# A change to a kernel

A Trainium2 kernel in Tile for eight cores. Each change is traced through the code before it is run; then its result is given, and at the end why.

## The inputs

From the reference program:

~~~python
kernel_name = 'mk_flamingo_gated_d1_seqx_r4_00dab9'
~~~

The reference program's inputs, by name, type and shape, before any split over the cores:

~~~text
x: bfloat16 [4, 512, 512]
ctx_512: bfloat16 [4, 512, 128]
g_xattn: bfloat16 [1]
g_ffn: bfloat16 [1]
L0_xattn_Wq: bfloat16 [512, 512]
L0_xattn_Wkv_expand: bfloat16 [1024, 128]
L0_xattn_Wout: bfloat16 [512, 512]
L0_ffn_w_gating: bfloat16 [2, 512, 2048]
L0_ffn_w_linear: bfloat16 [2048, 512]
~~~

## The kernel

This version passes the check below.

~~~python
import numpy as np
import ml_dtypes
import concourse.tile as tile
import concourse.bass as bass
from concourse import mybir
from concourse.masks import make_identity
from concourse.libnrt import ArmIdentity
from concourse.kernels.custom_comms.operand import get_peer_info
ALL = ("core_a", "core_b", "hbm")
BF = mybir.dt.bfloat16
F32 = mybir.dt.float32
U16 = mybir.dt.uint16
I32 = mybir.dt.int32
ALU = mybir.AluOpType
ACT = mybir.ActivationFunctionType
POOL = mybir.EngineType.Pool
SCALE = float(1.0 / np.sqrt(np.float32(32.0)))
EPS = 1e-5
MIN16 = 1.5 * 2.0 ** -6
def input_shard_spec():
    return {
        "x": (("core_a", "core_b"), None, None),
        "ctx_512": (("core_a", "core_b"), None, None),
        "L0_ffn_w_gating": (None, None, ALL),
        "L0_ffn_w_linear": (ALL, None),
    }
def quant_bf16(nc, tmp, out, in_, shape, tag):
    t = tmp.tile([128] + shape, U16, name="qt" + tag)
    m = tmp.tile([128] + shape, BF, name="qm" + tag)
    r = tmp.tile([128] + shape, BF, name="qr" + tag)
    nc.vector.tensor_scalar(out=t[:], in0=in_.bitcast(U16), scalar1=0x7F80, scalar2=0x40,
                            op0=ALU.bitwise_and, op1=ALU.bitwise_or)
    nc.vector.tensor_scalar(out=m[:], in0=t[:].bitcast(BF), scalar1=MIN16, scalar2=16.0,
                            op0=ALU.max, op1=ALU.mult)
    nc.vector.tensor_tensor(out=r[:], in0=in_, in1=m[:], op=ALU.add)
    nc.vector.tensor_tensor(out=out, in0=r[:], in1=m[:], op=ALU.subtract)
def kernel(tc, ins, outs):
    nc = tc.nc
    x, ctx = ins["x"], ins["ctx_512"]
    wq, wkv, wout = ins["L0_xattn_Wq"], ins["L0_xattn_Wkv_expand"], ins["L0_xattn_Wout"]
    wg, wl = ins["L0_ffn_w_gating"], ins["L0_ffn_w_linear"]
    gx, gf = ins["g_xattn"], ins["g_ffn"]
    out = outs[0]
    groups = [list(range(8))]
    pid = nc.sync.partition_id()
    par = nc.sync.snap(pid % 2)
    tri = (np.arange(128)[:, None] <= (2 * np.arange(64)[None, :] + np.arange(2)[:, None, None]))
    mask_d = nc.inline_tensor(np.concatenate([tri, tri], axis=2).astype(ml_dtypes.bfloat16), name="mask_tri")
    with (
        tc.sbuf_pool(name="const", bufs=1) as const,
        tc.sbuf_pool(name="work", bufs=2) as work,
        tc.sbuf_pool(name="qtmp", bufs=2) as qtmp,
        tc.sbuf_pool(name="ffn", bufs=3) as ffn,
        tc.sbuf_pool(name="qts", bufs=4) as qts,
        tc.psum_pool(name="ps_t", bufs=2) as ps_t,
        tc.psum_pool(name="ps_a", bufs=2) as ps_a,
        tc.psum_pool(name="ps_s", bufs=2) as ps_s,
        tc.manual_schedule(engines={mybir.EngineType.PE, mybir.EngineType.Activation, mybir.EngineType.DVE}),
    ):
        ctx_sb = const.tile([128, 4, 128], BF, name="ctx_sb")
        nc.scalar.dma_start(out=ctx_sb[:], in_=ctx[0].rearrange("(p k) f -> p k f", p=128))
        wkv_sb = const.tile([128, 8, 128], BF, name="wkv_sb")
        nc.scalar.dma_start(out=wkv_sb[:], in_=wkv.rearrange("(p k) f -> p k f", p=128))
        x_sb = const.tile([128, 2, 512], BF, name="x_sb")
        xv = x[0].rearrange("(b p two) d -> p b two d", p=128, two=2)
        nc.sync.dma_start(out=x_sb[:], in_=xv[:, :, bass.ds(par, 1), :].rearrange("p b o d -> p b (o d)"))
        wq_sb = const.tile([128, 4, 512], BF, name="wq_sb")
        for k in range(0, 4, 2):
            nc.sync.dma_start(out=wq_sb[:, k:k + 2], in_=wq.rearrange("(k p) f -> p k f", p=128)[:, k:k + 2])
        wg_sb = const.tile([128, 2, 4, 256], BF, name="wg_sb")
        for g in range(2):
            nc.sync.dma_start(out=wg_sb[:, g], in_=wg[g].rearrange("(k p) f -> p k f", p=128))
        mask = const.tile([128, 128], BF, name="mask")
        nc.sync.dma_start(out=mask[:], in_=mask_d[bass.ds(par, 1)].rearrange("o p c -> p (o c)"))
        wout_sb = const.tile([128, 4, 512], BF, name="wout_sb")
        nc.sync.dma_start(out=wout_sb[:], in_=wout.rearrange("(k p) f -> p k f", p=128))
        wl_sb = const.tile([128, 2, 512], BF, name="wl_sb")
        nc.sync.dma_start(out=wl_sb[:], in_=wl.rearrange("(k p) f -> p k f", p=128))
        g_sb = const.tile([128, 2], BF, name="g_sb")
        nc.sync.dma_start(out=g_sb[:, 0:1], in_=gx.rearrange("(o a) -> o a", o=1).to_broadcast((128, 1)))
        nc.sync.dma_start(out=g_sb[:, 1:2], in_=gf.rearrange("(o a) -> o a", o=1).to_broadcast((128, 1)))
        warm = const.tile([128, 512], BF, name="warm")
        nc.vector.memset(warm[:], 0.0)
        neghalf = const.tile([128, 1], F32, name="neghalf")
        nc.gpsimd.memset(neghalf[:], -0.5)
        ident = const.tile([128, 128], BF, name="ident")
        make_identity(nc, ident[:])
        qpad = const.tile([128, 4, 4, 256], BF, name="qpad")
        for g in range(4):
            nc.gpsimd.memset(qpad[:, g].bitcast(F32), 0.0)
        v1 = const.tile([128, 4, 16, 33], BF, name="v1")
        nc.gpsimd.memset(v1[:, :, :, 32:33], 1.0)
        P = [const.tile([128, 16, 256], BF, name="P0"), const.tile([128, 16, 512], BF, name="P1")]
        for b in range(2):
            nc.gpsimd.memset(P[b][:, :, 0:64].bitcast(F32), 0.0)
        warm_e = const.tile([128, 1], F32, name="warm_e")
        nc.scalar.activation(out=warm_e[:], in_=warm[:, 0:1], func=ACT.Exp)
        th = const.tile([128, 2], F32, name="th")
        pw = ps_a.tile([128, 512], F32, name="pa")
        for i in range(7):
            nc.tensor.matmul(pw[:], lhsT=warm[:, 0:128], rhs=warm[:], start=True, stop=True)
        def transposes(srcs):
            pt = ps_t.tile([128, 1024], BF, name="pt")
            for i, s in enumerate(srcs):
                nc.tensor.transpose(pt[:, i * 128:(i + 1) * 128], s, ident[:])
            return pt
        def layernorm_stats(src, name):
            st = work.tile([128, 6], F32, name=name + "st")
            mv = work.tile([128, 2], F32, name=name + "mv")
            rstd = work.tile([128, 1], F32, name=name + "rs")
            nc.vector.bn_stats(out=st[:], in_=src)
            nc.vector.bn_aggr(out=mv[:], in_=st[:])
            ve = work.tile([128, 1], F32, name=name + "ve")
            nc.vector.tensor_scalar(out=ve[:], in0=mv[:, 1:2], scalar1=EPS, scalar2=None, op0=ALU.add)
            nc.gpsimd.tensor_tensor(out=rstd[:], in0=ve[:], in1=neghalf[:], op=ALU.pow)
            return mv[:, 0:1], rstd[:]
        kT = const.tile([128, 4, 512], BF, name="kT")
        wqT = const.tile([128, 4, 512], BF, name="wqT")
        woutT = const.tile([128, 4, 512], BF, name="woutT")
        xnT = const.tile([128, 4, 256], BF, name="xnT")
        ctxT = const.tile([128, 512], BF, name="ctxT")
        wkvT = const.tile([128, 1024], BF, name="wkvT")
        def kproj(g):
            pk = ps_a.tile([128, 512], F32, name="pa")
            nc.tensor.matmul(pk[:], lhsT=wkvT[:, g * 128:(g + 1) * 128], rhs=ctxT[:], start=True, stop=True)
            nc.scalar.copy(out=kT[:, g, :], in_=pk[:])
        def vproj(k):
            pv = ps_a.tile([128, 512], F32, name="pa")
            nc.tensor.matmul(pv[:], lhsT=ctxT[:, k * 128:(k + 1) * 128], rhs=wkvT[:, 512:1024], start=True, stop=True)
            nc.scalar.copy(out=v1[:, k, :, 0:32], in_=pv[:].rearrange("p (h d) -> p h d", d=32))
        def wT(dst, src, g, copy):
            pt = transposes([src[:, g, i * 128:(i + 1) * 128] for i in range(4)])
            copy(out=dst[:, :, g * 128:(g + 1) * 128], in_=pt[:, :512].rearrange("p (i o) -> p i o", i=4))
        def wT2(dst, src, i, copy):
            pt = transposes([src[:, o, (i + j) * 128:(i + j + 1) * 128] for j in range(2) for o in range(4)])
            copy(out=dst[:, i:i + 2, :].rearrange("p i o -> p (i o)"), in_=pt[:])
        def qproj(g):
            pq = ps_a.tile([128, 512], F32, name="pa")
            for i in range(4):
                nc.tensor.matmul(pq[:, :256], lhsT=wqT[:, i, g * 128:(g + 1) * 128], rhs=xnT[:, i, :],
                                 start=(i == 0), stop=(i == 3))
            qT = qts.tile([128, 256], BF, name="qT")
            nc.scalar.copy(out=qT[:], in_=pq[:, :256])
            return qT
        def qpads(g, qT):
            for h in range(4):
                rows = slice(32 * h, 32 * h + 32)
                nc.vector.tensor_copy(out=qpad[rows, g, h, :], in_=qT[rows, :])
        def mask_mul(dst, n):
            nc.vector.tensor_tensor(out=dst[:, :, 64:192], in0=dst[:, :, 64:192],
                                    in1=mask[:].unsqueeze(1).to_broadcast((128, n, 128)), op=ALU.mult)
        def scores0(g):
            s = ps_s.tile([128, 1024], F32, name="s")
            for h in range(4):
                o = (h // 2) * 512 + (h % 2) * 192
                nc.tensor.matmul(s[:, o:o + 64], lhsT=kT[:, g, 128:256], rhs=qpad[:, g, h, 64:128],
                                 start=True, stop=True)
                nc.tensor.matmul(s[:, o + 64:o + 192], lhsT=kT[:, g, 0:128], rhs=qpad[:, g, h, 0:128],
                                 start=True, stop=True)
            dst = P[0][:, 4 * g:4 * g + 4]
            nc.scalar.activation(
                out=dst[:, :, 64:256].rearrange("p (b h) c -> p b h c", b=2),
                in_=s[:].rearrange("p (b c) -> p b c", b=2)[:, :, :384].rearrange("p b (h c) -> p b h c", h=2),
                func=ACT.Exp, scale=SCALE)
        def mask0(g):
            mask_mul(P[0][:, 4 * g:4 * g + 4], 4)
        def scores1(i):
            g, hp = i // 2, i % 2
            s = ps_s.tile([128, 1024], F32, name="s")
            for j in range(2):
                h, o = 2 * hp + j, 512 * j
                for kb, c, q0, n in ((3, 0, 192, 64), (2, 64, 128, 128), (1, 192, 128, 128), (0, 320, 128, 128)):
                    nc.tensor.matmul(s[:, o + c:o + c + n], lhsT=kT[:, g, kb * 128:(kb + 1) * 128],
                                     rhs=qpad[:, g, h, q0:q0 + n], start=True, stop=True)
            nc.scalar.activation(out=P[1][:, 2 * i:2 * i + 2, 64:512],
                                 in_=s[:].rearrange("p (b c) -> p b c", b=2)[:, :, :448], func=ACT.Exp, scale=SCALE)
        def mask1(i):
            mask_mul(P[1][:, 2 * i:2 * i + 2], 2)
        at = [const.tile([128, 16, 32], BF, name=f"at{b}") for b in range(2)]
        rec = const.tile([128, 2, 16], F32, name="rec")
        def av(b, half):
            n = 2 * b + 2
            po = ps_a.tile([128, 512], F32, name="pa")
            pov = po[:, :264].rearrange("p (h c) -> p h c", c=33)
            for h8 in range(8):
                hh = half * 8 + h8
                for j in range(n):
                    nc.tensor.matmul(pov[:, h8, :], lhsT=P[b][:, hh, j * 128:(j + 1) * 128],
                                     rhs=v1[:, n - 1 - j, hh, :], start=(j == 0), stop=(j == n - 1))
            rc = rec[:, b, half * 8:half * 8 + 8]
            nc.vector.reciprocal(out=rc.unsqueeze(2), in_=pov[:, :, 32:33])
            nc.vector.tensor_tensor(out=at[b][:, half * 8:half * 8 + 8, :], in0=pov[:, :, 0:32],
                                    in1=rc.unsqueeze(2).to_broadcast((128, 8, 32)), op=ALU.mult)
        attnT = const.tile([128, 2, 512], BF, name="attnT")
        x1 = const.tile([128, 2, 512], F32, name="x1")
        xqT = const.tile([128, 2, 512], BF, name="xqT")
        xqs = {}
        def at_transpose(b, half):
            atf = at[b][:].rearrange("p h d -> p (h d)")
            pt = transposes([atf[:, i * 128:(i + 1) * 128] for i in (2 * half, 2 * half + 1)])
            nc.vector.tensor_copy(out=attnT[:, b, half * 256:half * 256 + 256], in_=pt[:, :256])
        pas = {}
        def outproj(b, half):
            if half == 0:
                pas[b] = ps_a.tile([128, 512], F32, name="pa")
            for i in (2 * half, 2 * half + 1):
                nc.tensor.matmul(pas[b][:], lhsT=attnT[:, b, i * 128:(i + 1) * 128],
                                 rhs=woutT[:, i, :], start=(i == 0), stop=(i == 3))
            if half == 1:
                nc.vector.scalar_tensor_tensor(out=x1[:, b, :], in0=pas[b][:], scalar=th[:, 0:1],
                                               in1=x_sb[:, b, :], op0=ALU.mult, op1=ALU.add)
                xqs[b] = layernorm_stats(x1[:, b, :], "l2")
        def round_x(b):
            mean, rstd = xqs[b]
            xn = work.tile([128, 512], F32, name="xn2")
            t = work.tile([128, 512], I32, name="x2t")
            m = work.tile([128, 512], F32, name="x2m")
            r = work.tile([128, 512], F32, name="x2r")
            xq = work.tile([128, 512], BF, name="xq")
            H = [slice(0, 256), slice(256, 512)]
            for cs in H:
                nc.vector.tensor_scalar(out=xn[:, cs], in0=x1[:, b, cs], scalar1=mean, scalar2=rstd,
                                        op0=ALU.subtract, op1=ALU.mult)
            for cs in H:
                nc.vector.tensor_scalar(out=t[:, cs], in0=xn[:, cs].bitcast(I32), scalar1=0x7F800000,
                                        scalar2=0x00400000, op0=ALU.bitwise_and, op1=ALU.bitwise_or)
            for cs in H:
                nc.vector.tensor_scalar(out=m[:, cs], in0=t[:, cs].bitcast(F32), scalar1=MIN16, scalar2=2.0 ** 20,
                                        op0=ALU.max, op1=ALU.mult)
            for cs in H:
                nc.vector.tensor_tensor(out=r[:, cs], in0=xn[:, cs], in1=m[:, cs], op=ALU.add)
            for cs in H:
                nc.vector.tensor_tensor(out=xq[:, cs], in0=r[:, cs], in1=m[:, cs], op=ALU.subtract)
            xqs[b] = xq
        def xq_transpose(b):
            xq = xqs[b]
            pt = transposes([xq[:, i * 128:(i + 1) * 128] for i in range(4)])
            nc.vector.tensor_copy(out=xqT[:, b, :], in_=pt[:, :512])
        wgq = [const.tile([128, 2, 4, 128], BF, name=f"wgq{h}") for h in range(2)]
        wlq = const.tile([128, 1024], BF, name="wlq")
        wga = [const.tile([128, 8, 1024], BF, name=f"wga{h}") for h in range(2)]
        wla = const.tile([128, 8, 1024], BF, name="wla")
        def quant_wg(h, g):
            quant_bf16(nc, qtmp, wgq[h][:, g], wg_sb[:, g, :, h * 128:(h + 1) * 128], [4, 128], "w")
        def quant_wl(i):
            quant_bf16(nc, qtmp, wlq[:, i * 512:(i + 1) * 512].rearrange("p (k f) -> p k f", k=4),
                       wl_sb[:, i, :].rearrange("p (k f) -> p k f", k=4), [4, 128], "w")
        pt = transposes([ctx_sb[:, k, :] for k in range(4)])
        nc.vector.tensor_copy(out=ctxT[:].rearrange("f (p k) -> f p k", k=4),
                              in_=pt[:, :512].rearrange("f (k p) -> f p k", k=4))
        pt = transposes([wkv_sb[:, k, :] for k in range(8)])
        wkvTv = wkvT[:].rearrange("f (p k) -> f p k", k=8)
        ptv = pt[:].rearrange("f (k p) -> f p k", k=8)
        nc.scalar.copy(out=wkvTv[:, 0:64, :], in_=ptv[:, 0:64, :])
        kproj(0)
        kproj(1)
        stats = [layernorm_stats(x_sb[:, b, :], "l1") for b in range(2)]
        xns = []
        for b in range(2):
            xn = work.tile([128, 512], BF, name="xn")
            nc.vector.tensor_scalar(out=xn[:], in0=x_sb[:, b, :], scalar1=stats[b][0], scalar2=stats[b][1],
                                    op0=ALU.subtract, op1=ALU.mult)
            xns.append(xn)
        def xn_transpose(b):
            pt = transposes([xns[b][:, i * 128:(i + 1) * 128] for i in range(4)])
            nc.vector.tensor_copy(out=xnT[:, :, b * 128:(b + 1) * 128],
                                  in_=pt[:, :512].rearrange("p (i c) -> p i c", i=4))
        nc.scalar.copy(out=wkvTv[:, 64:128, :], in_=ptv[:, 64:128, :])
        xn_transpose(0)
        kproj(2)
        wT(wqT, wq_sb, 0, nc.scalar.copy)
        xn_transpose(1)
        kproj(3)
        wT(wqT, wq_sb, 1, nc.vector.tensor_copy)
        qt0 = qproj(0)
        quant_wg(0, 0)
        wT(wqT, wq_sb, 2, nc.scalar.copy)
        qt1 = qproj(1)
        qpads(0, qt0)
        wT(wqT, wq_sb, 3, nc.vector.tensor_copy)
        qt2 = qproj(2)
        scores0(0)
        qpads(1, qt1)
        qt3 = qproj(3)
        scores0(1)
        quant_wg(0, 1)
        vproj(0)
        qpads(2, qt2)
        mask0(0)
        scores0(2)
        vproj(1)
        qpads(3, qt3)
        mask0(1)
        scores0(3)
        wT2(woutT, wout_sb, 0, nc.vector.tensor_copy)
        av(0, 0)
        mask0(2)
        scores1(0)
        wT2(woutT, wout_sb, 2, nc.vector.tensor_copy)
        at_transpose(0, 0)
        nc.scalar.activation(out=th[:], in_=g_sb[:], func=ACT.Tanh)
        scores1(1)
        mask0(3)
        av(0, 1)
        outproj(0, 0)
        scores1(2)
        quant_wg(1, 0)
        scores1(3)
        at_transpose(0, 1)
        outproj(0, 1)
        scores1(4)
        mask1(0)
        mask1(1)
        mask1(2)
        round_x(0)
        scores1(5)
        mask1(3)
        vproj(2)
        vproj(3)
        av(1, 0)
        scores1(6)
        scores1(7)
        xq_transpose(0)
        quant_wg(1, 1)
        mask1(4)
        mask1(5)
        mask1(6)
        mask1(7)
        quant_wl(0)
        quant_wl(1)
        with tc.collective(replica_groups=groups, shared_outs=[wga[0][:], wga[1][:], wla[:]], sems=3) as cc:
            srcs = [wgq[0][:].rearrange("p g k f -> p (g k f)"), wgq[1][:].rearrange("p g k f -> p (g k f)"), wlq[:]]
            dsts = [wga[0], wga[1], wla]
            incs = []
            for i in range(3):
                incs.append(cc.remote_dma_broadcast_einops(dsts[i][:], srcs[i], remote_sem=cc.sems[i],
                                                           repeat="R p f -> S p R f"))
            for i in range(3):
                cc.wait_inc(cc.sems[i], incs[i], acquire=[dsts[i][:]])
        aq = [const.tile([128, 16, 128], BF, name=f"aq{b}") for b in range(2)]
        class Gate:
            def __init__(self, b, u):
                self.b, self.h, self.rr = b, u // 2, u % 2
                self.s = ps_s.tile([128, 1024], F32, name="s")
            def mm(self, *js):
                for j in js:
                    w = wga[self.h][:, 4 * self.rr + j, :].rearrange("p (g k f) -> p g k f", g=2, k=4)
                    for g in range(2):
                        o = g * 512 + j * 128
                        for k in range(4):
                            nc.tensor.matmul(self.s[:, o:o + 128], lhsT=w[:, g, k, :],
                                             rhs=xqT[:, self.b, k * 128:(k + 1) * 128],
                                             start=(k == 0), stop=(k == 3))
                return self
            def gelu(self):
                ge = work.tile([128, 512], BF, name="ge")
                nc.scalar.activation(out=ge[:], in_=self.s[:, 0:512], func=ACT.Gelu_apprx_tanh)
                self.a = ffn.tile([128, 512], BF, name="a")
                nc.vector.tensor_tensor(out=self.a[:], in0=self.s[:, 512:1024], in1=ge[:], op=ALU.mult)
                return self
            def quant(self):
                c = 8 * self.h + 4 * self.rr
                quant_bf16(nc, qtmp, aq[self.b][:, c:c + 4, :].rearrange("p c t -> p (c t)"), self.a[:], [512], "a")
        o_sb = [const.tile([128, 512], BF, name=f"o{b}") for b in range(2)]
        def down(b, c0, n):
            py = ps_a.tile([128, 512], F32, name="pa")
            for c in range(16):
                h, r = c // 8, c % 8
                nc.tensor.matmul(py[:, :n], lhsT=aq[b][:, c, :],
                                 rhs=wla[:, r, h * 512 + c0:h * 512 + c0 + n], start=(c == 0), stop=(c == 15))
            nc.vector.scalar_tensor_tensor(out=o_sb[b][:, c0:c0 + n], in0=py[:, :n], scalar=th[:, 1:2],
                                           in1=x1[:, b, c0:c0 + n], op0=ALU.mult, op1=ALU.add)
        u0 = Gate(0, 0).mm(0)
        av(1, 1)
        u0.mm(1)
        at_transpose(1, 0)
        at_transpose(1, 1)
        u0.mm(2, 3)
        outproj(1, 0)
        outproj(1, 1)
        u0.gelu()
        u1 = Gate(0, 1).mm(0, 1, 2, 3).gelu()
        round_x(1)
        u0.quant()
        u1.quant()
        u2 = Gate(0, 2).mm(0, 1)
        xq_transpose(1)
        u2.mm(2, 3).gelu().quant()
        Gate(0, 3).mm(0, 1, 2, 3).gelu().quant()
        for u in range(4):
            Gate(1, u).mm(0, 1, 2, 3).gelu().quant()
        PIECES = [(0, 0, 512), (1, 0, 256), (1, 256, 256)]
        for b, c0, n in PIECES:
            down(b, c0, n)
        recv = [const.tile([128, 4, 2, n], BF, name=f"recv{i}") for i, (b, c0, n) in enumerate(PIECES)]
        outv = out.rearrange("b (k p two) d -> p b k two d", p=128, two=2)
        with tc.collective(replica_groups=groups, shared_outs=[r[:] for r in recv], sems=len(PIECES)) as cc:
            for i, (b, c0, n) in enumerate(PIECES):
                for arm in tc.SwitchCoreId([POOL], n=128):
                    rank = arm.logical % 8
                    dst = next(a for a in map(lambda k: ArmIdentity(k, n=128), range(128))
                               if a.logical == arm.logical - rank)
                    if rank == 0:
                        if i == 0:
                            cc.wait_entry_barrier(synchronizes=[r[:] for r in recv])
                        total = 0
                        for k in range(128):
                            a = ArmIdentity(k, n=128)
                            if a.logical // 8 == arm.logical // 8 and a.logical != arm.logical:
                                total += get_peer_info(a.pa, arm.pa).peer_dma_mask.bit_count()
                        cc.wait_inc(cc.sems[i], total, acquire=[recv[i][:]])
                    else:
                        info = get_peer_info(arm.pa, dst.pa)
                        cc.remote_dma(recv[i][:, rank // 2, rank % 2, :], o_sb[b][:, c0:c0 + n],
                                      remote_sem=cc.sems[i], pid=dst.pa.pnc, routing_id=dst.pa.rid,
                                      dma_engine_mask=info.peer_dma_mask)
                cs = slice(c0, c0 + n)
                with tc.If(pid == 0):
                    nc.sync.dma_start(out=outv[:, 0, b, 0, cs], in_=o_sb[b][:, cs])
                    nc.sync.dma_start(out=outv[:, 0, b, 1, cs], in_=recv[i][:, 0, 1, :])
                    for bb in range(1, 4):
                        nc.sync.dma_start(out=outv[:, bb, b, :, cs], in_=recv[i][:, bb, :, :])
~~~

## The check

Each version is built for the chip and then run in the instruction-level simulator with its race detector on. The run must end, and the outputs must be finite and agree with the reference within bounds. A version can fail by a data race, a semaphore race, a deadlock, NaN or inf, wrong values, a read of memory that it has not written, or a refusal by the build. The simulator fills memory that was never written with NaN and refuses most reads of bytes that still belong to an earlier tile. Tile gives a tile its slot at its first write; tiles of one tag take their slots in the order in which the code first writes them, while other ready work may be reordered; a deadlock over slots is found when the kernel is built.

## Change 1, to the kernel above

~~~diff
--- before.py
+++ after.py
@@ -24,16 +24,27 @@
         "L0_ffn_w_gating": (None, None, ALL),
         "L0_ffn_w_linear": (ALL, None),
     }
-def quant_bf16(nc, tmp, out, in_, shape, tag):
-    t = tmp.tile([128] + shape, U16, name="qt" + tag)
-    m = tmp.tile([128] + shape, BF, name="qm" + tag)
-    r = tmp.tile([128] + shape, BF, name="qr" + tag)
-    nc.vector.tensor_scalar(out=t[:], in0=in_.bitcast(U16), scalar1=0x7F80, scalar2=0x40,
-                            op0=ALU.bitwise_and, op1=ALU.bitwise_or)
-    nc.vector.tensor_scalar(out=m[:], in0=t[:].bitcast(BF), scalar1=MIN16, scalar2=16.0,
-                            op0=ALU.max, op1=ALU.mult)
-    nc.vector.tensor_tensor(out=r[:], in0=in_, in1=m[:], op=ALU.add)
-    nc.vector.tensor_tensor(out=out, in0=r[:], in1=m[:], op=ALU.subtract)
+class Quant:
+    def __init__(self, nc, tmp, out, in_, shape, tag, eng=None):
+        self.nc, self.out, self.in_, self.eng = nc, out, in_, eng or nc.vector
+        self.t = tmp.tile([128] + shape, U16, name="qt" + tag)
+        self.m = tmp.tile([128] + shape, BF, name="qm" + tag)
+        self.r = tmp.tile([128] + shape, BF, name="qr" + tag)
+        self.k = 0
+    def step(self, n=1):
+        for _ in range(n):
+            if self.k == 0:
+                self.nc.vector.tensor_scalar(out=self.t[:], in0=self.in_.bitcast(U16), scalar1=0x7F80, scalar2=0x40,
+                                             op0=ALU.bitwise_and, op1=ALU.bitwise_or)
+            elif self.k == 1:
+                self.nc.vector.tensor_scalar(out=self.m[:], in0=self.t[:].bitcast(BF), scalar1=MIN16, scalar2=16.0,
+                                             op0=ALU.max, op1=ALU.mult)
+            elif self.k == 2:
+                self.eng.tensor_tensor(out=self.r[:], in0=self.in_, in1=self.m[:], op=ALU.add)
+            elif self.k == 3:
+                self.eng.tensor_tensor(out=self.out, in0=self.r[:], in1=self.m[:], op=ALU.subtract)
+            self.k += 1
+        return self
 def kernel(tc, ins, outs):
     nc = tc.nc
     x, ctx = ins["x"], ins["ctx_512"]
@@ -59,14 +70,16 @@
     ):
         ctx_sb = const.tile([128, 4, 128], BF, name="ctx_sb")
         nc.scalar.dma_start(out=ctx_sb[:], in_=ctx[0].rearrange("(p k) f -> p k f", p=128))
-        wkv_sb = const.tile([128, 8, 128], BF, name="wkv_sb")
-        nc.scalar.dma_start(out=wkv_sb[:], in_=wkv.rearrange("(p k) f -> p k f", p=128))
+        wq_sb = const.tile([128, 4, 512], BF, name="wq_sb")
+        wqv = wq.rearrange("(k p) f -> p k f", p=128)
+        nc.scalar.dma_start(out=wq_sb[:, 0:2], in_=wqv[:, 0:2])
         x_sb = const.tile([128, 2, 512], BF, name="x_sb")
         xv = x[0].rearrange("(b p two) d -> p b two d", p=128, two=2)
-        nc.sync.dma_start(out=x_sb[:], in_=xv[:, :, bass.ds(par, 1), :].rearrange("p b o d -> p b (o d)"))
-        wq_sb = const.tile([128, 4, 512], BF, name="wq_sb")
-        for k in range(0, 4, 2):
-            nc.sync.dma_start(out=wq_sb[:, k:k + 2], in_=wq.rearrange("(k p) f -> p k f", p=128)[:, k:k + 2])
+        wkv_sb = const.tile([128, 8, 128], BF, name="wkv_sb")
+        nc.sync.dma_start(out=x_sb[:, 0, :], in_=xv[:, 0, bass.ds(par, 1), :].rearrange("p o d -> p (o d)"))
+        nc.sync.dma_start(out=wkv_sb[:], in_=wkv.rearrange("(p k) f -> p k f", p=128))
+        nc.sync.dma_start(out=x_sb[:, 1, :], in_=xv[:, 1, bass.ds(par, 1), :].rearrange("p o d -> p (o d)"))
+        nc.sync.dma_start(out=wq_sb[:, 2:4], in_=wqv[:, 2:4])
         wg_sb = const.tile([128, 2, 4, 256], BF, name="wg_sb")
         for g in range(2):
             nc.sync.dma_start(out=wg_sb[:, g], in_=wg[g].rearrange("(k p) f -> p k f", p=128))
@@ -96,9 +109,10 @@
         warm_e = const.tile([128, 1], F32, name="warm_e")
         nc.scalar.activation(out=warm_e[:], in_=warm[:, 0:1], func=ACT.Exp)
         th = const.tile([128, 2], F32, name="th")
-        pw = ps_a.tile([128, 512], F32, name="pa")
-        for i in range(7):
-            nc.tensor.matmul(pw[:], lhsT=warm[:, 0:128], rhs=warm[:], start=True, stop=True)
+        pw = ps_s.tile([128, 1024], F32, name="s")
+        def fill(n):
+            for _ in range(n):
+                nc.tensor.matmul(pw[:, 0:512], lhsT=warm[:, 0:128], rhs=warm[:], start=True, stop=True)
         def transposes(srcs):
             pt = ps_t.tile([128, 1024], BF, name="pt")
             for i, s in enumerate(srcs):
@@ -134,18 +148,21 @@
         def wT2(dst, src, i, copy):
             pt = transposes([src[:, o, (i + j) * 128:(i + j + 1) * 128] for j in range(2) for o in range(4)])
             copy(out=dst[:, i:i + 2, :].rearrange("p i o -> p (i o)"), in_=pt[:])
-        def qproj(g):
+        def qproj(b, gs):
+            n = len(gs)
             pq = ps_a.tile([128, 512], F32, name="pa")
-            for i in range(4):
-                nc.tensor.matmul(pq[:, :256], lhsT=wqT[:, i, g * 128:(g + 1) * 128], rhs=xnT[:, i, :],
-                                 start=(i == 0), stop=(i == 3))
-            qT = qts.tile([128, 256], BF, name="qT")
-            nc.scalar.copy(out=qT[:], in_=pq[:, :256])
+            for j, g in enumerate(gs):
+                for i in range(4):
+                    nc.tensor.matmul(pq[:, j * 128:(j + 1) * 128], lhsT=wqT[:, i, g * 128:(g + 1) * 128],
+                                     rhs=xnT[:, i, b * 128:(b + 1) * 128], start=(i == 0), stop=(i == 3))
+            qT = qts.tile([128, 4, 128], BF, name="qT")
+            nc.scalar.copy(out=qT[:, :n].rearrange("p g q -> p (g q)"), in_=pq[:, :n * 128])
             return qT
-        def qpads(g, qT):
+        def qpads(b, gs, qT):
             for h in range(4):
                 rows = slice(32 * h, 32 * h + 32)
-                nc.vector.tensor_copy(out=qpad[rows, g, h, :], in_=qT[rows, :])
+                nc.vector.tensor_copy(out=qpad[rows, gs[0]:gs[-1] + 1, h, b * 128:(b + 1) * 128],
+                                      in_=qT[rows, :len(gs)])
         def mask_mul(dst, n):
             nc.vector.tensor_tensor(out=dst[:, :, 64:192], in0=dst[:, :, 64:192],
                                     in1=mask[:].unsqueeze(1).to_broadcast((128, n, 128)), op=ALU.mult)
@@ -241,93 +258,92 @@
         wga = [const.tile([128, 8, 1024], BF, name=f"wga{h}") for h in range(2)]
         wla = const.tile([128, 8, 1024], BF, name="wla")
         def quant_wg(h, g):
-            quant_bf16(nc, qtmp, wgq[h][:, g], wg_sb[:, g, :, h * 128:(h + 1) * 128], [4, 128], "w")
+            return Quant(nc, qtmp, wgq[h][:, g], wg_sb[:, g, :, h * 128:(h + 1) * 128], [4, 128], "w")
         def quant_wl(i):
-            quant_bf16(nc, qtmp, wlq[:, i * 512:(i + 1) * 512].rearrange("p (k f) -> p k f", k=4),
-                       wl_sb[:, i, :].rearrange("p (k f) -> p k f", k=4), [4, 128], "w")
+            return Quant(nc, qtmp, wlq[:, i * 512:(i + 1) * 512].rearrange("p (k f) -> p k f", k=4),
+                         wl_sb[:, i, :].rearrange("p (k f) -> p k f", k=4), [4, 128], "l", nc.gpsimd)
+        def xn_transpose(b, xn):
+            pt = transposes([xn[:, i * 128:(i + 1) * 128] for i in range(4)])
+            nc.vector.tensor_copy(out=xnT[:, :, b * 128:(b + 1) * 128],
+                                  in_=pt[:, :512].rearrange("p (i c) -> p i c", i=4))
+        def normed(b, st):
+            xn = work.tile([128, 512], BF, name="xn")
+            nc.vector.tensor_scalar(out=xn[:], in0=x_sb[:, b, :], scalar1=st[0], scalar2=st[1],
+                                    op0=ALU.subtract, op1=ALU.mult)
+            return xn
+        fill(5)
         pt = transposes([ctx_sb[:, k, :] for k in range(4)])
         nc.vector.tensor_copy(out=ctxT[:].rearrange("f (p k) -> f p k", k=4),
                               in_=pt[:, :512].rearrange("f (k p) -> f p k", k=4))
+        wT(wqT, wq_sb, 0, nc.scalar.copy)
+        wT(wqT, wq_sb, 1, nc.scalar.copy)
+        st0 = layernorm_stats(x_sb[:, 0, :], "l1")
+        fill(2)
         pt = transposes([wkv_sb[:, k, :] for k in range(8)])
         wkvTv = wkvT[:].rearrange("f (p k) -> f p k", k=8)
         ptv = pt[:].rearrange("f (k p) -> f p k", k=8)
         nc.scalar.copy(out=wkvTv[:, 0:64, :], in_=ptv[:, 0:64, :])
+        st1 = layernorm_stats(x_sb[:, 1, :], "l1")
+        xn0 = normed(0, st0)
+        fill(2)
         kproj(0)
+        xn_transpose(0, xn0)
         kproj(1)
-        stats = [layernorm_stats(x_sb[:, b, :], "l1") for b in range(2)]
-        xns = []
-        for b in range(2):
-            xn = work.tile([128, 512], BF, name="xn")
-            nc.vector.tensor_scalar(out=xn[:], in0=x_sb[:, b, :], scalar1=stats[b][0], scalar2=stats[b][1],
-                                    op0=ALU.subtract, op1=ALU.mult)
-            xns.append(xn)
-        def xn_transpose(b):
-            pt = transposes([xns[b][:, i * 128:(i + 1) * 128] for i in range(4)])
-            nc.vector.tensor_copy(out=xnT[:, :, b * 128:(b + 1) * 128],
-                                  in_=pt[:, :512].rearrange("p (i c) -> p i c", i=4))
+        qt01 = qproj(0, (0, 1))
+        xn1 = normed(1, st1)
         nc.scalar.copy(out=wkvTv[:, 64:128, :], in_=ptv[:, 64:128, :])
-        xn_transpose(0)
+        wT(wqT, wq_sb, 2, nc.vector.tensor_copy)
+        qpads(0, (0, 1), qt01)
+        wT(wqT, wq_sb, 3, nc.scalar.copy)
+        scores0(0)
+        xn_transpose(1, xn1)
+        qt23 = qproj(0, (2, 3))
+        scores0(1)
         kproj(2)
-        wT(wqT, wq_sb, 0, nc.scalar.copy)
-        xn_transpose(1)
+        q00 = quant_wg(0, 0).step(2)
+        qpads(0, (2, 3), qt23)
+        mask0(0)
         kproj(3)
-        wT(wqT, wq_sb, 1, nc.vector.tensor_copy)
-        qt0 = qproj(0)
-        quant_wg(0, 0)
-        wT(wqT, wq_sb, 2, nc.scalar.copy)
-        qt1 = qproj(1)
-        qpads(0, qt0)
-        wT(wqT, wq_sb, 3, nc.vector.tensor_copy)
-        qt2 = qproj(2)
-        scores0(0)
-        qpads(1, qt1)
-        qt3 = qproj(3)
-        scores0(1)
-        quant_wg(0, 1)
+        q00.step(2)
+        qt1 = qproj(1, (0, 1, 2, 3))
+        scores0(2)
+        q01 = quant_wg(0, 1).step(2)
+        mask0(1)
         vproj(0)
-        qpads(2, qt2)
-        mask0(0)
-        scores0(2)
+        scores0(3)
         vproj(1)
-        qpads(3, qt3)
-        mask0(1)
-        scores0(3)
-        wT2(woutT, wout_sb, 0, nc.vector.tensor_copy)
+        q01.step(2)
+        qpads(1, (0, 1, 2, 3), qt1)
         av(0, 0)
+        wT2(woutT, wout_sb, 0, nc.scalar.copy)
         mask0(2)
         scores1(0)
+        at_transpose(0, 0)
+        mask0(3)
         wT2(woutT, wout_sb, 2, nc.vector.tensor_copy)
-        at_transpose(0, 0)
+        scores1(1)
         nc.scalar.activation(out=th[:], in_=g_sb[:], func=ACT.Tanh)
-        scores1(1)
-        mask0(3)
         av(0, 1)
         outproj(0, 0)
         scores1(2)
-        quant_wg(1, 0)
+        at_transpose(0, 1)
+        q10 = quant_wg(1, 0).step(2)
         scores1(3)
-        at_transpose(0, 1)
         outproj(0, 1)
+        q10.step(2)
+        q11 = quant_wg(1, 1).step(1)
         scores1(4)
-        mask1(0)
-        mask1(1)
-        mask1(2)
         round_x(0)
-        scores1(5)
-        mask1(3)
         vproj(2)
         vproj(3)
-        av(1, 0)
+        scores1(5)
         scores1(6)
         scores1(7)
         xq_transpose(0)
-        quant_wg(1, 1)
-        mask1(4)
-        mask1(5)
-        mask1(6)
-        mask1(7)
-        quant_wl(0)
-        quant_wl(1)
+        q11.step(3)
+        for i in range(8):
+            mask1(i)
+        ql = [quant_wl(i).step(4) for i in range(2)]
         with tc.collective(replica_groups=groups, shared_outs=[wga[0][:], wga[1][:], wla[:]], sems=3) as cc:
             srcs = [wgq[0][:].rearrange("p g k f -> p (g k f)"), wgq[1][:].rearrange("p g k f -> p (g k f)"), wlq[:]]
             dsts = [wga[0], wga[1], wla]
@@ -360,7 +376,7 @@
                 return self
             def quant(self):
                 c = 8 * self.h + 4 * self.rr
-                quant_bf16(nc, qtmp, aq[self.b][:, c:c + 4, :].rearrange("p c t -> p (c t)"), self.a[:], [512], "a")
+                Quant(nc, qtmp, aq[self.b][:, c:c + 4, :].rearrange("p c t -> p (c t)"), self.a[:], [512], "a").step(4)
         o_sb = [const.tile([128, 512], BF, name=f"o{b}") for b in range(2)]
         def down(b, c0, n):
             py = ps_a.tile([128, 512], F32, name="pa")
@@ -370,16 +386,18 @@
                                  rhs=wla[:, r, h * 512 + c0:h * 512 + c0 + n], start=(c == 0), stop=(c == 15))
             nc.vector.scalar_tensor_tensor(out=o_sb[b][:, c0:c0 + n], in0=py[:, :n], scalar=th[:, 1:2],
                                            in1=x1[:, b, c0:c0 + n], op0=ALU.mult, op1=ALU.add)
-        u0 = Gate(0, 0).mm(0)
+        u0 = Gate(0, 0).mm(0, 1)
+        av(1, 0)
+        u0.mm(2, 3)
         av(1, 1)
-        u0.mm(1)
+        u1 = Gate(0, 1).mm(0)
         at_transpose(1, 0)
         at_transpose(1, 1)
-        u0.mm(2, 3)
+        u0.gelu()
+        u1.mm(1, 2)
         outproj(1, 0)
         outproj(1, 1)
-        u0.gelu()
-        u1 = Gate(0, 1).mm(0, 1, 2, 3).gelu()
+        u1.mm(3).gelu()
         round_x(1)
         u0.quant()
         u1.quant()
~~~

### Trace

1. Hunks in order.
 - `quant_bf16` becomes class `Quant`: four steps, tiles `qt/qm/qr`+tag, optional engine for steps 2 and 3.
 - Loads: `wq_sb` is split over the scalar and sync queues, `x_sb` into two halves, `wkv_sb` moves to sync.
 - `pw` moves from `ps_a` tag `pa` to `ps_s` tag `s`, used by `fill(n)`.
 - `qproj(b, gs)` and `qpads(b, gs, qT)`: `qT` is now [128,4,128], in pool `qts` with bufs=4.
 - `quant_wl` uses tag `"l"` and `nc.gpsimd`. `xn_transpose` and `normed` are rewritten, and the main schedule is reordered.
 - `Gate.quant` calls `.step(4)`. `av(1, 0)` moves behind the weight collective, and the u0/u1 matmuls are interleaved differently.

2. Loads. `xv[:, 0, bass.ds(par, 1), :]` is [128,1,512], rearranged `p o d -> p (o d)` to [128,512], which matches `x_sb[:, 0, :]`. The second half is alike. `wqv[:, 0:2]` and `wqv[:, 2:4]` together cover all four k. `wT(wqT, wq_sb, 0/1)` reads the scalar-queue half and `wT(..., 2/3)` the sync half. Tile orders each read behind its DMA, and every byte has a writer.

3. PSUM slots. `ps_t` has 2 banks, `ps_a` 2, `ps_s` 2 tiles of 4 KiB = 4 banks: eight as before. Does `pw` block tag `s`? Its last access is the third `fill(2)`, before `kproj(0)`. `scores0(0)` takes the other slot, and `scores0(1)` takes the slot of `pw`, long released. `pw[:, 0:512]` is one bank, 512 fp32.

4. Tag `pt`: #1 ctx, #2 and #3 wT 0/1, #4 wkv, #5 `xn_transpose(0)`, #6 wT 2. Tile #4 lives until `nc.scalar.copy(out=wkvTv[:, 64:128, :], ...)`. Between its two copies only #5 is needed, and #3 was copied out earlier on ACT. Tile #6 is first written after the second copy in code order. No cycle.

5. Tag `pa`: the order is kproj0, kproj1, qproj(0,(0,1)), and ACT drains them in that order. `pas[0]` lives from `outproj(0, 0)` to `outproj(0, 1)`. Between them stand `scores1(2)`, `at_transpose`, `quant_wg` and `scores1(3)`, none of which takes `pa`. Closed.

6. Accumulation in `qproj`: for `qproj(1, (0,1,2,3))`, j=0 writes columns 0:128 with i=0..3, then j=1 writes 128:256, up to j=3 at 384:512. Each `start` clears the written bits of the whole bank, as the Trainium skill's PSUM page says, but not the data. Earlier groups are finished by then, and nothing accumulates onto them again. Sums hold.

7. Are the q values in place before the scores? `qproj(0,(0,1))` reads `wqT[:, i, 0:256]` (wT 0/1 issued) and `xnT[:, i, 0:128]` (`xn_transpose(0)`). `qpads(0,(0,1))` writes `qpad[rows, 0:2, h, 0:128]` from `qT[rows, :2]`, both [32,2,128]. `scores0(0)` reads `qpad[:, 0, h, 64:128]` and `0:128`: only the b=0 half, with zeros off the head's rows from the memset. `scores0(1)` follows `kproj(1)`. `scores0(2)` follows `kproj(2)` and `qpads(0,(2,3))`, and `scores0(3)` follows `kproj(3)`. `scores1(0)` reads 128:256, written by `qpads(1,(0,1,2,3))` before `av(0, 0)`. The unwritten part of `qT` for n=2 is never read.

8. `kproj` uses `wkvT` columns 0:512, which are p 0:64 times k=8, the first copy. `vproj` uses 512:1024, the second copy, issued earlier. `av(0, 0)` reads heads 0..7 of P[0], masked by `mask0(0)` and `mask0(1)`, and v1 for k=0,1. `av(0, 1)` follows `mask0(2)` and `mask0(3)`. `av(1, *)` follows `mask1(0..7)` and `vproj(2)`/`(3)`. `outproj(0, 0)` follows both `wT2`. The `th` write precedes its read in `outproj(0, 1)`.

9. `Quant` completeness: q00 2+2, q01 2+2, q10 2+2, q11 1+3, ql 4 each, gate 4. All reach k=4 before the collective sends. GpSimd runs bf16 `tensor_tensor` on SBUF operands only, which is legal. The bf16 result of the add rounds as before. The Trainium skill does not say that the two engines round a bf16 output alike, yet both compute elementwise in fp32.

10. Gate: u0 and u1 hold both `s` slots, and Gate(0,2) starts after both gelus. `av(1, 0)` only moves PE work behind the collective wait, and the collective needs nothing from it. No cycle.

11. SBUF growth: tags `qtl`, `qml`, `qrl` are new, each 4·128·2 = 1024 B with bufs=2: 6144 B. `qT` grows from 512 to 1024 B times 4: +2048 B. Growth is 8192 B per partition, so is there room? Const, in bytes:
 - ctx_sb 1024, wkv 2048, x 2048, wq 4096, wg 4096, mask 256, wout 4096, wl 2048: 19712.
 - warm 1024, ident 256, qpad 8192, v1 4224, P0 8192, P1 16384: 38272, running 57984.
 - kT, wqT, woutT 12288, xnT 2048, ctxT 1024, wkvT 2048: 17408, running 75392.
 - at 2048, rec 128, attnT 2048, x1 4096, xqT 2048, wgq 4096, wlq 2048: 16512, running 91904.
 - wga 32768, wla 16384, aq 8192, o 2048, recv 8192+4096+4096: 75776, running 167680. Tiny tiles are extra.

12. Other pools. `work`: xn 1024, xn2, x2t, x2m, x2r 8192, xq 1024, ge 1024 = 11264, times 2 = 22528, plus small statistics. `qtmp`: three tag groups of 3072 times 2 = 18432. `ffn` 3072. `qts` 4096. The total is 167680+22528+18432+3072+4096 = 215808, plus a few hundred bytes.

13. Limit: the Trainium skill's SBUF page gives 224 KiB less 16 KiB of DMA descriptor scratch, about 208 KiB = 212992 B. The changed kernel exceeds it by at least 2816 B. The kernel before needed 207616 B plus the small tiles and fits. All pools open in one `with` and stay open to the end, and each name is its own tag, so nothing is given back for reuse. Only a smaller reserve than 16 KiB would let it through, and the printed lines do not change the reserve.

14. Weighing: order, slots, sums and initialised bytes all close. The space total does not: 8 KiB was added where about 5 KiB remained. The forecast is that allocation of the pools is refused at build, before any run. The uncertainty lies in the exact usable size.

Verdict before the run: the build refuses it (chance of passing: 27 in 100).

### Result

The version was refused by the build.

~~~text
ValueError: Not enough space for pool "qts" with 4 kb per partition, max_allocated=0 in MemoryType.SB. There was 0.46875 kb per partition left
Pool allocated at kernel.py:79
~~~

## Trying a fix

Steps 11 to 13 found it: "qts" asks 4 kb, 0.46875 kb is left, so 3616 B are missing: step 13's 2816 B plus 800 B of small tiles. Tag "l" in `quant_wl` costs 6144 B; sharing "w" returns them, whereas bufs=3 on "qts" would save only 1024 B.

~~~diff
--- before.py
+++ after.py
@@ -262,5 +262,5 @@
         def quant_wl(i):
             return Quant(nc, qtmp, wlq[:, i * 512:(i + 1) * 512].rearrange("p (k f) -> p k f", k=4),
-                         wl_sb[:, i, :].rearrange("p (k f) -> p k f", k=4), [4, 128], "l", nc.gpsimd)
+                         wl_sb[:, i, :].rearrange("p (k f) -> p k f", k=4), [4, 128], "w", nc.gpsimd)
         def xn_transpose(b, xn):
             pt = transposes([xn[:, i * 128:(i + 1) * 128] for i in range(4)])
~~~

With 480 + 6144 = 6624 B free, "qts" takes 4096 and leaves 2528. The two `quant_wl` tiles reuse the slots of q10 and q11, whose four steps all stand earlier in DVE order, so no cycle arises. GpSimd keeps its add and subtract. The remaining risk is a fault hidden behind the build refusal: the rounding of the bf16 add on GpSimd, or the reordered schedule, neither of which has yet run. Chance of passing: 83 in 100.

The patched version passed the check.

The run confirms that sharing tag "w" gives the pools room and that the reordered schedule and the GpSimd add pass the check; the patched version was not run on a chip. "800 B of small tiles" is false: the small tiles hold 180 B, and the printed lines do not settle the rest. The patch cures the fault for the check and gives up only the separate slots of `quant_wl`.

## Why change 1 failed

The deciding rule is in the message: a pool must fit in what the earlier pools leave, and all of these pools stay open to the end. The usable size is about 208 KiB, as step 13 took it. Before the change `quant_wl` shared tag "w" and a `qT` slot held 512 B, so 4576 B were spare, against a growth of 8192 B.

On a chip. The build refuses this version, so no program exists and nothing reaches a chip.

The trace in hindsight. The verdict was right. Steps 11 to 13 decided it, and their sum of 211712 B before `qts` recounts correctly.
Step 14's "about 5 KiB remained" is false: 4576 B remained.
Step 3's "third `fill(2)`" is false: `fill(2)` is called twice, and that is the second.
Step 9's "All reach k=4 before the collective sends" is false for the Gate quants, which run after the weight collective.
Step 10's "only moves PE work" is false: `av(1, 0)` also issues a reciprocal and a multiply on the Vector engine.
The refusal tested nothing of the order, slots and values in steps 2 to 10. The patched version then passed, which bears out their conclusions that slots, order and values hold, and shows that the bf16 add and subtract on GpSimd keep the outputs within the bounds of the check.

To carry over. When a change gives temporaries a new tag or enlarges the largest tile of a tag, multiply that tile's size, padded to 32 B, by the tag's `bufs` and add up all SBUF pools that are open together in bytes, small tiles included, against the about 208 KiB that SBUF leaves after the descriptor scratch.
